# A change to a kernel

A Trainium2 kernel in raw Bass. Each change is traced through the code before it is run; then its result is given, and at the end why.

## The inputs

From the reference program:

~~~python
kernel_name = 'mk_decoder_preln_d1_seqx_r4_682b52'
~~~

The reference program's inputs, by name, type and shape:

~~~text
x: float32 [8, 512, 256]
ctx_1024: float32 [8, 64, 256]
mask_BxSxS2_if1: int32 [8, 512, 64]
L0_attn_w_qkv: float32 [768, 256]
L0_attn_w_out: float32 [256, 256]
L0_xattn_Wq: float32 [256, 256]
L0_xattn_bq: float32 [256]
L0_xattn_Wk: float32 [256, 256]
L0_xattn_bk: float32 [256]
L0_xattn_Wv: float32 [256, 256]
L0_xattn_bv: float32 [256]
L0_xattn_Wo: float32 [256, 256]
L0_xattn_bo: float32 [256]
L0_ffn_Wqkv: float32 [768, 256]
L0_ffn_bqkv: float32 [768]
L0_ffn_Wo: float32 [256, 256]
L0_ffn_bo: float32 [256]
L0_ffn_g1: float32 [256]
L0_ffn_be1: float32 [256]
L0_ffn_g2: float32 [256]
L0_ffn_be2: float32 [256]
L0_ffn_Wg: float32 [8, 256]
L0_ffn_W1: float32 [8, 256, 1024]
L0_ffn_b1: float32 [8, 1024]
L0_ffn_W2: float32 [8, 1024, 256]
L0_ffn_b2: float32 [8, 256]
~~~

## The kernel

This version passes the check below. Parts that the changes do not touch are left out, as marked.

~~~python
from contextlib import ExitStack
from dataclasses import dataclass
from itertools import islice
import concourse.bass as bass
from concourse import mybir
F32 = mybir.dt.float32
BF16 = mybir.dt.bfloat16
I32 = mybir.dt.int32
U32 = mybir.dt.uint32
ALU = mybir.AluOpType
ACT = mybir.ActivationFunctionType
AX = mybir.AxisListType
P = 128
B, S, D = 8, 512, 256
KD = D // P
TILES = S // P
# ... lines 17 to 35 left out
        self.sem = ctx.enter_context(nc.semaphore(name))
        self.per, self.ahead = per, ahead
    def count(self, n, k):
        return n * self.per + (k + self.ahead)
# ... lines 40 to 47 left out
def wait_apart(eng, passed, sem, value):
    eng.wait_ge(sem, value)
    eng.sem_inc(passed.sem, 1)
# ... lines 51 to 67 left out
FRONT_FILLS = ["xT0", "xT1", "q0", "k0", "q1", "k1", "shiftA", "v0", "v1"]
FILLS = ["s3", "oT0", "oT1", "xT0", "xT1", "out0", "out1", "q0", "k0", "xT2_0", "xT2_1", "q2_0", "q2_1", "s0",
         "q1", "shiftB", "k1", "s1", "shiftT2", "s2", "shiftA", "ctxT", "k2", "v2", "out2_0", "out2_1", "v0", "v1"]
FIRST_FILLS = [f for f in FILLS if f not in CROSS_FILLS]
LAST_FILLS = ["s3", "oT0", "oT1", "out0", "out1", "xT2_0", "xT2_1", "q2_0", "q2_1", "s0", "shiftB", "s1", "shiftT2",
              "ctxT", "k2", "s2"]
HELD_FILLS = {"held_v2": "v2", "held_out2_0": "out2_0", "held_out2_1": "out2_1"}
END_FILLS = ["s3", "oT0", "oT1", "out0", "out1", "held_v2", "xT2_0", "xT2_1", "q2_0", "q2_1", "shiftT2",
                 "held_out2_0", "held_out2_1", "out2_0", "out2_1"]
PROJECTIONS = ("q0", "k0", "q1", "k1")
HALF = HEADS // 2
# ... lines 79 to 82 left out
CROSS_MAX, HALF_MAX = 2 * TILES, len(HALF_ORDER)
# ... lines 84 to 89 left out
def attention_program(nc, t, mem, later_loads, x_in, group_loaded, x2_stored, waits_passed):
    ctx = ExitStack()
    with ctx:
        def sb(name, shape, dt=F32):
            return ctx.enter_context(nc.sbuf_tensor(name, shape, dt))
# ... lines 95 to 115 left out
        half = sb("half", [P, TILES])
        eps = sb("eps", [P, TILES])
# ... lines 118 to 141 left out
        probs = sb("probs", [P, 2, GROUP_COLS])
# ... lines 143 to 242 left out
        passed, pool_passed, sp_passed = waits_passed
# ... lines 244 to 295 left out
        def work_claim(pe, n, name):
            order = work_order(n)
            j = order.index(name)
            if j >= 2:
                pe.wait_ge(*released(n, order[j - 2]))
            elif order is not FRONT_FILLS:
                pe.wait_ge(*released(n - 1, (work_order(n - 1) if isinstance(n, int) else FILLS)[j - 2]))
            return work_bank(n, name)
        def work_take(eng, n, name):
            eng.wait_ge(work_full.sem, work_filled(n, name))
            return work_bank(n, name)
# ... lines 307 to 1015 left out
                def keep_warm(bank, count):
                    for _ in range(count):
                        nc.tensor.matmul(bank, ident[:, :], mask_qk[:, :, :].rearrange("p a k -> p (a k)"), start=True, stop=True,
                                         skip_group_check=True)
# ... lines 1020 to 1152 left out
                def output(n, name, src, w, ready=None):
                    if ready and name[-1] == "0":
                        pe.wait_ge(ready.sem, ready.count(n, KD))
                    ps = work_claim(pe, *held(n, name))
                    i = int(name[-1])
                    for c in (2 * i, 2 * i + 1):
                        for tile in range(KD):
                            mm = nc.tensor.matmul(ps[:, (c % 2) * D:(c % 2 + 1) * D], src[:, tile, c * P:(c + 1) * P],
                                                  w[:, tile, :], start=(tile == 0 and c % 2 == 0),
                                                  stop=(tile == KD - 1), skip_group_check=True)
                    mm.then_inc(work_full.sem, 1)
# ... lines 1164 to 1514 left out
REGION = B * S + P
SPARE_TILES = 10
ROW = D + 4
NO_TOKEN = float(1 << 20)
E, DF = 8, 1024
KF = DF // P
MH, MD = 4, 64
M_SCALE = MD ** -0.5
POS = 16
NGROUPS = S // (TILES * POS)
# ... lines 1525 to 1534 stand in the diff
OPENING_FILLS = [f for f in MIX_FILLS if f not in ROUTE_FILLS]
CLOSING_FILLS = ["out0", "out1", "out2", "out3"]
QUADS, QUAD = 4, 32
BLOCKS = TILES * MH
# ... lines 1539 to 1582 left out
def first_steps(ctx, nc):
    return FirstSteps(ctx.enter_context(nc.sbuf_tensor("e_row", [P, UNROLL, ROW], F32)),
                      ctx.enter_context(nc.sbuf_tensor("e_w1_now", [P, 2, KD, DF], F32)),
                      [Signal(ctx, nc, f"e_row_loaded{u}", 16) for u in range(UNROLL)],
                      Signal(ctx, nc, "e_w1_ready", KD))
def mixing_program(nc, t, mem, consts, keep, ahead, x_in, group_loaded, x2_stored, waits_passed):
    ctx = ExitStack()
    with ctx:
        def sb(name, shape, dt=F32):
            return ctx.enter_context(nc.sbuf_tensor(name, shape, dt))
# ... lines 1593 to 1600 left out
        ones16 = sb("ones16", [P, P], BF16)
        b_qs = sb("m_b_qs", [P, KD])
        half = sb("m_half", [P, TILES])
        eps = sb("m_eps", [P, TILES])
# ... lines 1605 to 1609 left out
        moments1 = sb("m_moments1", [P, TILES, 2])
        veps1 = sb("m_veps1", [P, TILES])
        rstd1 = sb("m_rstd1", [P, TILES])
# ... lines 1613 to 1617 left out
        gate_sums = sb("m_gate_sums", [P, 3, E])
        logit = sb("m_logit", [P, 4, TILES, E])
        w_o_back = ahead.w1_now[:, 0, 1, 0:KD * D].rearrange("p (j n) -> p j n", j=KD)
        ones = ahead.w1_now[:, 0, 1, KD * D:KD * D + P]
        qT = ahead.w1_now[:, 1, 0, :].rearrange("p (k s) -> p k s", k=KD)
        kT = ahead.w1_now[:, 1, 1, :].rearrange("p (k s) -> p k s", k=KD)
        least = sb("m_least", [P, 2, BLOCKS // 2])
        probs = sb("m_probs", [P, 2, BLOCKS // 2, QUAD])
# ... lines 1626 to 1629 left out
        mixed = sb("m_mixed", [P, TILES, GATED])
        rows = sb("m_rows", [P, 2, TILES, ROW])
        best = sb("m_best", [P, TILES])
        is_best = sb("m_is_best", [P, TILES, E])
        order = sb("m_order", [P, TILES, E])
        first = sb("m_first", [P, TILES])
        chosen = sb("m_chosen", [P, TILES, E], BF16)
        place = sb("m_place", [P, TILES, E])
        own_place = sb("m_own_place", [P, TILES, E])
        slot_f = sb("m_slot_f", [P, TILES])
# ... lines 1640 to 1658 stand in the diff
        ln_stats = signal("m_ln_stats", TILES)
        ln_moments = signal("m_ln_moments", TILES)
        ln_veps = signal("m_ln_veps", 1)
# ... lines 1662 to 1664 left out
        ln1_stats = route_signal("m_ln1_stats", TILES)
        ln1_moments = route_signal("m_ln1_moments", TILES)
        ln1_veps = route_signal("m_ln1_veps", 1)
        ln1_rstd = route_signal("m_ln1_rstd", 1)
        ln1_scaled = route_signal("m_ln1_scaled", TILES)
        y_ready = route_signal("m_y_ready", TILES)
# ... lines 1671 to 1685 left out
        mixed_ready = route_signal("m_mixed_ready", TILES)
# ... lines 1687 to 1690 left out
        logit_steps = route_signal("m_logit_steps", 4)
        choice_steps = route_signal("m_choice_steps", 4)
        chosen_ready = route_signal("m_chosen_ready", 1)
        own_place_ready = route_signal("m_own_place_ready", 1)
        slot_f_ready = route_signal("m_slot_f_ready", 1)
        slot_ready = route_signal("m_slot_ready", 1)
        next_row_ready = route_signal("m_next_row_ready", 1, 1)
        place_ready = route_signal("m_place_ready", 1, 1)
        next_row_kept = route_signal("m_next_row_kept", 1, 1)
# ... lines 1700 to 1702 left out
        tables = signal("m_tables", 0)
        mask_made = signal("m_mask_made", 0)
        weights_loaded = signal("m_weights_loaded", 0)
        passed, pool_passed, _ = waits_passed
        def released(n, name):
            kind, k = name.rstrip("0123"), int(name[-1]) if name[-1] in "0123" else 0
            sig, count = {
                "xT": (xT_ready, KD + k + 1), "q": (q_ready, KD + k + 1), "k": (k_ready, KD + k + 1),
                "v": (v_ready, TILES + k + 1), "out": (mixed_ready, k + 1), "ranks": (next_row_ready, k + 1),
                "ranks_held": (next_row_ready, 0),
# ... lines 1713 to 1719 stand in the diff
                n, name = NGROUPS, "ranks_held"
            return sum(len(work_order(m)) for m in range(-1, n)) + work_order(n).index(name) + 1
        def work_bank(n, name):
            return ps_work[:, (work_filled(n, name) + 1) % 2, :]
        def work_claim(pe, n, name):
            if name == "ranks" and n == NGROUPS - 1:
                n, name = NGROUPS, "ranks_held"
            order = work_order(n)
            j = order.index(name)
            if j >= 2:
                pe.wait_ge(*released(n, order[j - 2]))
            elif n >= 0:
                pe.wait_ge(*released(n - 1, work_order(n - 1)[j - 2]))
            return work_bank(n, name)
        def work_take(eng, n, name):
            eng.wait_ge(work_full.sem, work_filled(n, name))
            return work_bank(n, name)
# ... lines 1737 to 1744 stand in the diff
                def load_x(m):
                    for s in range(B):
                        sp.dma_start(x_in[s:P:B, :, :],
                                     t["x2_groups"][m, s].rearrange("(c i) d -> i c d", i=POS)).then_inc(x_loaded.sem, 16)
                def load_expert(e):
                    for k in range(KD):
                        sp.dma_start(keep["w1"][:, k, bass.ds(e * DF, DF)],
                                     t["e_w1"][e, k * P:(k + 1) * P, :]).then_inc(weights_loaded.sem, 16)
# ... lines 1753 to 1759 stand in the diff
                for n in range(-1, NGROUPS - 1):
                    sp.wait_ge(xT_ready.sem, xT_ready.next(n, KD))
                    load_expert(n + 1)
                    if n < NGROUPS - 3:
# ... lines 1764 to 1770 stand in the diff
            @block.gpsimd
            def _(pool):
                nc.gpsimd.memset(half[:, :], -0.5).then_inc(consts_set.sem, 1)
                nc.gpsimd.memset(eps[:, :], EPS).then_inc(consts_set.sem, 1)
                nc.gpsimd.memset(ones16[:, :], 1.0).then_inc(consts_set.sem, 1)
# ... lines 1776 to 1778 left out
                nc.gpsimd.tensor_scalar(b_qs[:, :], b_q[:, :], M_SCALE, None, ALU.mult).then_inc(consts_set.sem, 1)
# ... lines 1780 to 1789 left out
                def ln_first(m):
                    layernorm_rstd(nc, pool, moments, veps, eps[:, :], half[:, :], rstd, ln_moments, ln_veps, ln_rstd, m)
                def bias(n, half_):
                    pool.wait_ge(ln_done.sem, ln_done.count(n, TILES))
# ... lines 1794 to 1818 stand in the diff
                        sent = rows_sent[(n - 1) % 2]
                        wait_apart(pool, pool_passed, sent.sem, sent.count((n - 1) // 2, 0))
                    wait_apart(pool, pool_passed, token_next.sem, token_next.count(n, 0))
                    nc.gpsimd.tensor_copy(rows[:, (n - 1) % 2, :, D], token[:, :]).then_inc(token_written.sem, 1)
# ... lines 1823 to 1831 stand in the diff
                            in_=rows[:, (n - 1) % 2, c, :], in_offset=None).then_inc(rows_sent[(n - 1) % 2].sem, 16)
                def iteration(n, ahead=True, more=True):
                    if ahead:
                        for h in range(2):
                            if n > 0:
# ... lines 1837 to 1845 stand in the diff
                        number_rows(n)
                ln_first(0)
# ... lines 1848 to 1854 left out
                for n in range(2, NGROUPS):
                    iteration(n, ahead=n < NGROUPS - 1, more=n < NGROUPS - 2)
                    send_rows(n - 1)
# ... lines 1858 to 1865 stand in the diff
            def _(dve):
                def ln_statistics(m):
                    if isinstance(m, int) and m == 0:
# ... lines 1869 to 1878 left out
                def shift_scores(n):
                    dve.wait_ge(scores_full.sem, scores_full.count(n, 1))
                    ps = ps_scores[:, :, 0:BLOCKS // 2 * QUAD].rearrange("p o (b k) -> p o b k", k=QUAD)
                    nc.vector.tensor_reduce(least[:, :, :], ps, AX.X, ALU.max, negate=True).then_inc(least_ready.sem, 1)
                    dve.wait_ge(least_ready.sem, least_ready.count(n, 1))
                    nc.vector.tensor_tensor(probs[:, :, :, :], ps, least[:, :, :].unsqueeze(3).broadcast_to(wide_blocks),
                                            ALU.add).then_inc(shifted_ready.sem, 1)
# ... lines 1886 to 1895 left out
                def turn(n):
# ... lines 1897 to 1899 left out
                    nc.vector.transpose(probsT[:, :, :, :].rearrange("p a b k -> p (a b k)"),
                                        probs[:, :, :, :].rearrange("p a b k -> p (a b k)")).then_inc(turned.sem, 1)
                def mix(n, i):
                    if i == 0:
                        dve.wait_ge(xnb_ready.sem, xnb_ready.count(n, 0))
                    if i == 0:
                        dve.wait_ge(gate_kept.sem, gate_kept.count(n, 0))
                    ps = work_take(dve, n, f"out{i}")
                    nc.vector.tensor_tensor(mixed[:, i, :], ps[:, 0:GATED], xnb[:, (n - 1) % 2, i, :], ALU.add
                                            ).then_inc(mixed_ready.sem, 1)
                def make_gates():
                    for k in range(KD):
                        scaled_by_norm = w_qkv[:, k, 3 * D:3 * D + E]
                        nc.vector.tensor_scalar(scaled_by_norm, w_g[:, k, :], g1_column[:, k:k + 1], None, ALU.mult).then_inc(gates_made.sem, 1)
                        nc.vector.tensor_scalar(gates[:, k, 0, :], w_g[:, k, :], g1_column[:, k:k + 1], None, ALU.mult).then_inc(gates_made.sem, 1)
                        nc.vector.tensor_scalar(gates[:, k, 1, :], w_g[:, k, :], be1_column[:, k:k + 1], None, ALU.mult).then_inc(gates_made.sem, 1)
                        nc.vector.tensor_scalar(gates[:, k, 2, :], w_g[:, k, :], g1_column[:, k:k + 1], b_o_column[:, k:k + 1],
                                                ALU.mult, ALU.mult).then_inc(gates_made.sem, 1)
                def keep_gate(n):
                    dve.wait_ge(v_ready.sem, v_ready.count(n, TILES))
                    if n == 0:
# ... lines 1921 to 1986 stand in the diff
                    if route:
                        mix(n, 1)
                        if not closing:
                            mix(n, 2)
                    normalise(n)
                    if closing:
                        turn(n)
                        mix(n, 2)
                    if route:
                        mix(n, 3)
                    if not closing:
# ... lines 1998 to 2059 stand in the diff
                ln_statistics(1)
                ln_apply(1)
                for n in range(NGROUPS):
                    iteration(n, more=n < NGROUPS - 2)
                last_route(NGROUPS)
                step_tables()
            @block.scalar
            def _(act):
                def exps(n):
                    act.wait_ge(shifted_ready.sem, shifted_ready.count(n, 1))
                    nc.scalar.activation(probs[:, :, :, :], probs[:, :, :, :], ACT.Exp).then_inc(exp_done.sem, 1)
# ... lines 2071 to 2136 left out
            def _(pe):
# ... lines 2138 to 2179 left out
                def keep_warm(count):
                    for _ in range(count):
                        nc.tensor.matmul(ps_scores[:, 0, :], ident[:, :], before[:, :].unsqueeze(1).broadcast_to([P, TILES, P]),
                                         start=True, stop=True, skip_group_check=True)
# ... lines 2184 to 2202 left out
                def heads(n):
# ... lines 2204 to 2207 left out
                    for c in range(TILES):
                        for tile in range(KD):
                            for odd in range(2):
                                h = 2 * tile + odd
                                col = QUAD * (TILES * tile + c)
                                for r in range(QUADS):
                                    keys = slice(QUAD * r, QUAD * (r + 1))
                                    mm = nc.tensor.matmul(ps_heads[MD * odd:MD * (odd + 1), r, col:col + QUAD],
# ... lines 2216 to 2223 stand in the diff
                        for tile in range(KD):
# ... lines 2225 to 2241 stand in the diff
                def iteration(n, project=True, route=True):
                    if project:
                        features(n)
                    if route:
                        output(n)
# ... lines 2247 to 2255 left out
                pe.sem_inc(next_row_ready.sem, 1)
                pe.sem_inc(place_ready.sem, 1)
# ... lines 2258 to 2266 left out
                pe.wait_ge(gates_ready.sem, 3)
                scores(0)
                iteration(0, route=False)
# ... lines 2270 to 2284 stand in the diff
def expert_program(nc, t, mem, identf, keep, ahead, waits_passed):
    ctx = ExitStack()
    with ctx:
        def sb(name, shape, dt=F32):
            return ctx.enter_context(nc.sbuf_tensor(name, shape, dt))
# ... lines 2290 to 2294 left out
        half = sb("e_half", [P, 1])
        eps = sb("e_eps", [P, 1])
# ... lines 2297 to 2303 left out
        summed = sb("e_summed", [P, 2, D])
# ... lines 2305 to 2332 left out
        passed, pool_passed, _ = waits_passed
# ... lines 2334 to 2484 left out
                def output(i, u):
                    j, s = i * UNROLL + u, u % 2
                    e = expert_of(pe, j)
                    pe.wait_ge(hT_ready.sem, hT_ready.count(j, KF))
                    for f in range(KF):
                        mm = nc.tensor.matmul(ps_out[:, s, 0:D], hT[:, s, f, :], w2[:, bass.ds(e * KF * D + f * D, D)],
                                              start=(f == 0), stop=(f == KF - 1))
                    mm.then_inc(out_full.sem, 1)
# ... lines 2493 to 2504 left out
def decoder_block(nc, t):
# ... lines 2506 to 2509 left out
    with ExitStack() as ctx:
        ps_ab = ctx.enter_context(nc.psum_tensor("ps_ab", [P, 4, 512], F32))
        mem = {name: ctx.enter_context(nc.psum_tensor(name, [P, 2, 512], F32)) for name in ("ps_c", "ps_d")}
        mem.update(ps_ab=ps_ab, ps_a=ps_ab[:, 0:2, :], ps_b=ps_ab[:, 2:4, :])
# ... lines 2514 to 2520 left out
        keep = {name: ctx.enter_context(nc.sbuf_tensor("keep_" + name, shape, F32)) for name, shape in shapes.items()}
        for name in ("row_table", "expert_table"):
            keep[name] = ctx.enter_context(nc.sbuf_tensor("keep_" + name, [P, TABLE], I32))
        ahead = first_steps(ctx, nc)
        mixing_program(nc, t, mem, consts, keep, ahead, x_in, group_loaded, x2_stored, waits_passed)
        expert_program(nc, t, mem, consts["identf"], keep, ahead, waits_passed)
def constants():
# ... lines 2528 to 2530 left out
    own = np.where(i[None, :] <= i[:, None], 0, NEG)
    previous = np.where(i[None, :] > i[:, None], 0, NEG)
    first = np.where(i[None, :] < PREFIX, 0, previous)
# ... lines 2534 to 2538 left out
    sel_head = np.zeros((P, MH, P))
    for h in range(MH):
        sel_head[[h, MH + h], h] = 1
    e = np.arange(E)
    fp32 = {
        "c_identity": eye, "c_prefix_rows": prefix_rows, "c_prefix_ones": prefix_ones,
# ... lines 2545 to 2553 stand in the diff
        "c_mask_kq": np.concatenate([own.T, first.T, own.T, previous.T, own.T], 1),
        "c_mask_prefix": np.broadcast_to(np.where(i % 32 < PREFIX, 0, NEG)[:, None], (P, 256)), "c_sel_head": sel_head,
        "c_mask_pos": np.where(i[:, None] % POS == i % POS, 0, NEG), "c_before": i[:, None] < i,
    }
    out = {k: np.ascontiguousarray(v, np.float32) for k, v in fp32.items()}
    out.update({k: np.ascontiguousarray(np.asarray(v, np.float32)).astype(mybir.dt.np(BF16)) for k, v in bf16.items()})
# ... lines 2560 to 2592 left out
~~~

## The check

Each version is built for the chip and then run in the instruction-level simulator with its race detector on. The run must end, and the outputs must be finite and agree with the reference within bounds. A version can fail by a data race, a semaphore race, a deadlock, NaN or inf, wrong values, a read of memory that it has not written, or a refusal by the build. The simulator fills memory that was never written with NaN and refuses most reads of bytes that still belong to an earlier tile.

## Change 1, to the kernel above

~~~diff
--- before.py
+++ after.py
@@ -1525,10 +1525,11 @@
 STEPS = B * S // P + E - 1
 TABLE = STEPS + 2
 CONSTS_SET = 5
-TABLE_STEPS = 14
-WEIGHT_LOADS = 16 * (2 + E * (KD + 1))
+ROW_STEPS = 9
+TABLE_STEPS = 11
+WEIGHT_LOADS = 16 * (1 + E * (KD + 1))
 ROUTE_FILLS = ["out0", "out1", "out2", "out3", "ranks"]
-HALVES_FILLS = ["out0", "out1", "ranks_held", "out2", "out3", "ranks0", "ranks1"]
+LAST_FILLS_MIX = ["out0", "out1", "out2", "out3", "ranks_held", "ranks"]
 GATED = D + E
 PROJECT_FILLS = ["xT0", "xT1", "q0", "q1", "k0", "k1", "v0", "v1", "v2", "v3"]
 MIX_FILLS = ["xT0", "xT1", "out0", "out1", "out2", "out3", "q0", "q1", "k0", "k1", "v0", "v1", "v2", "v3", "ranks"]
@@ -1640,19 +1641,15 @@
         slot = sb("m_slot", [P, 2, TILES], U32)
         next_row = sb("m_next_row", [P, 2, E])
         token = sb("m_token", [P, TILES])
-        tile_rows = sb("m_tile_rows", [P, 64])
-        counts = sb("m_counts", [P, E])
-        tiles_of = sb("m_tiles_of", [P, E])
-        tiles_upto_all = sb("m_tiles_upto_all", [P, E, E])
-        tiles_upto = sb("m_tiles_upto", [P, E])
+        counts = sb("m_counts", [P, E], I32)
+        rows_of_expert = sb("m_rows_of_expert", [P, E], I32)
+        rows_upto_all = sb("m_rows_upto_all", [P, E, E])
+        rows_upto = sb("m_rows_upto", [P, E])
+        skipped = sb("m_skipped", [P, E])
         expert_f = sb("m_expert_f", [P, TABLE])
-        step0 = sb("m_step0", [P, TABLE])
-        row_a = sb("m_row_a", [P, TABLE])
-        row_b = sb("m_row_b", [P, TABLE])
-        row_f = sb("m_row_f", [P, TABLE])
-        tile_need = probs[:, :, :, :].rearrange("p a b k -> p (a b k)").rearrange("p (e k) -> p e k", e=E)
+        row_skip = sb("m_row_skip", [P, TABLE])
         gone = probsT[:, :, :, :].rearrange("p a b k -> p (a b k)")[:, 0:TABLE * E].rearrange("p (j e) -> p j e", e=E)
-        passed_tiles = qT[:, 0, 0:TABLE * E].rearrange("p (j e) -> p j e", e=E)
+        skips_of = qT[:, 0, 0:TABLE * E].rearrange("p (j e) -> p j e", e=E)
         ps_heads, ps_scores, ps_work = mem["ps_ab"], mem["ps_c"], mem["ps_d"]
         consts_set = signal("m_consts_set", 0)
         x_loaded = signal("m_x_loaded", 16 * B, -16 * B)
@@ -1713,7 +1710,7 @@
             }[kind]
             return sig.sem, sig.count(n, count)
         def work_order(n):
-            special = {-1: PROJECT_FILLS, 0: OPENING_FILLS, NGROUPS - 1: CLOSING_FILLS, NGROUPS: HALVES_FILLS}
+            special = {-1: PROJECT_FILLS, 0: OPENING_FILLS, NGROUPS - 1: CLOSING_FILLS, NGROUPS: LAST_FILLS_MIX}
             return special.get(n, MIX_FILLS) if isinstance(n, int) else MIX_FILLS
         def work_filled(n, name):
             if name == "ranks" and n == NGROUPS - 1:
@@ -1737,8 +1734,6 @@
         def all_rows_written(eng):
             for sent in rows_sent:
                 eng.wait_ge(sent.sem, sent.count(NGROUPS // 2, 0))
-        def post_norm_parts(n):
-            return (slice(0, 2), slice(2, TILES)) if isinstance(n, int) and n == NGROUPS else (slice(0, TILES),)
         with nc.Block() as block:
             @block.sync
             def _(sp):
@@ -1753,7 +1748,6 @@
                     sp.dma_start(keep["w2"][:, bass.ds(e * KF * D, KF * D)].rearrange("p (j d) -> p j d", j=KF),
                                  t["e_w2"][e].rearrange("(j p) d -> p j d", p=P)).then_inc(weights_loaded.sem, 16)
                 sp.dma_start(keep["b1"][:, :], t["e_b1"]).then_inc(weights_loaded.sem, 16)
-                sp.dma_start(tile_rows[:, :], t["c_tile_rows"]).then_inc(weights_loaded.sem, 16)
                 sp.wait_ge(x2_stored.sem, x2_stored.count(B, 16))
                 sp.wait_ge(ln_done.sem, ln_done.count(0, TILES))
                 load_x(1)
@@ -1764,7 +1758,7 @@
                         sp.wait_ge(ln_done.sem, ln_done.count(n, 3 * TILES))
                         load_x(n + 3)
                 sp.wait_ge(weights_loaded.sem, WEIGHT_LOADS)
-                sp.wait_ge(tables.sem, TABLE_STEPS)
+                sp.wait_ge(tables.sem, ROW_STEPS)
                 all_rows_written(sp)
                 for j in range(2):
                     ahead.load_row(t, sp, keep, j, j)
@@ -1794,25 +1788,25 @@
                     own = slice(2 * half_, 2 * half_ + 2)
                     nc.gpsimd.tensor_tensor(xnb[:, n % 2, own, 0:D], xn[:, own, :], b_o[:, :].unsqueeze(1).broadcast_to([P, 2, D]),
                                             ALU.add).then_inc(xnb_ready.sem, 1)
-                def post_norm_rstd(n, k, own):
-                    pool.wait_ge(ln1_moments.sem, ln1_moments.count(n, own.stop))
-                    nc.gpsimd.tensor_tensor(veps1[:, own], moments1[:, own, 1], eps[:, own], ALU.add).then_inc(ln1_veps.sem, 1)
-                    pool.wait_ge(ln1_veps.sem, ln1_veps.count(n, k + 1))
-                    nc.gpsimd.tensor_tensor(rstd1[:, own], veps1[:, own], half[:, own], ALU.pow).then_inc(ln1_rstd.sem, 1)
-                def logits(n, k, own):
-                    wide = [P, own.stop - own.start, E]
-                    pool.wait_ge(mixed_ready.sem, mixed_ready.count(n, own.stop))
-                    nc.gpsimd.tensor_tensor(logit[:, 0, own, :], moments1[:, own, 0:1].broadcast_to(wide),
+                def post_norm_rstd(n):
+                    pool.wait_ge(ln1_moments.sem, ln1_moments.count(n, TILES))
+                    nc.gpsimd.tensor_tensor(veps1[:, :], moments1[:, :, 1], eps[:, :], ALU.add).then_inc(ln1_veps.sem, 1)
+                    pool.wait_ge(ln1_veps.sem, ln1_veps.count(n, 1))
+                    nc.gpsimd.tensor_tensor(rstd1[:, :], veps1[:, :], half[:, :], ALU.pow).then_inc(ln1_rstd.sem, 1)
+                def logits(n):
+                    wide = [P, TILES, E]
+                    pool.wait_ge(mixed_ready.sem, mixed_ready.count(n, TILES))
+                    nc.gpsimd.tensor_tensor(logit[:, 0, :, :], moments1[:, :, 0:1].broadcast_to(wide),
                                             gate_sums[:, 0:1, :].broadcast_to(wide), ALU.mult).then_inc(logit_steps.sem, 1)
-                    pool.wait_ge(logit_steps.sem, logit_steps.count(n, 4 * k + 1))
-                    nc.gpsimd.tensor_tensor(logit[:, 1, own, :], mixed[:, own, D:GATED], logit[:, 0, own, :],
+                    pool.wait_ge(logit_steps.sem, logit_steps.count(n, 1))
+                    nc.gpsimd.tensor_tensor(logit[:, 1, :, :], mixed[:, :, D:GATED], logit[:, 0, :, :],
                                             ALU.subtract).then_inc(logit_steps.sem, 1)
-                    pool.wait_ge(logit_steps.sem, logit_steps.count(n, 4 * k + 2))
-                    pool.wait_ge(ln1_rstd.sem, ln1_rstd.count(n, k + 1))
-                    nc.gpsimd.tensor_tensor(logit[:, 2, own, :], logit[:, 1, own, :], rstd1[:, own].unsqueeze(2).broadcast_to(wide),
+                    pool.wait_ge(logit_steps.sem, logit_steps.count(n, 2))
+                    pool.wait_ge(ln1_rstd.sem, ln1_rstd.count(n, 1))
+                    nc.gpsimd.tensor_tensor(logit[:, 2, :, :], logit[:, 1, :, :], rstd1[:, :].unsqueeze(2).broadcast_to(wide),
                                             ALU.mult).then_inc(logit_steps.sem, 1)
-                    pool.wait_ge(logit_steps.sem, logit_steps.count(n, 4 * k + 3))
-                    nc.gpsimd.tensor_tensor(logit[:, 3, own, :], logit[:, 2, own, :], gate_sums[:, 1:2, :].broadcast_to(wide),
+                    pool.wait_ge(logit_steps.sem, logit_steps.count(n, 3))
+                    nc.gpsimd.tensor_tensor(logit[:, 3, :, :], logit[:, 2, :, :], gate_sums[:, 1:2, :].broadcast_to(wide),
                                             ALU.add).then_inc(logit_steps.sem, 1)
                 def number_rows(n):
                     if n >= 3:
@@ -1823,9 +1817,9 @@
                     wait_apart(pool, pool_passed, token_written.sem, token_written.count(n, 1))
                     nc.gpsimd.tensor_scalar(token[:, :], token[:, :], float(TILES * POS), None,
                                             ALU.add).then_inc(token_next.sem, 1)
-                def send_rows(n, tiles=range(TILES), part=0):
+                def send_rows(n, tiles=range(TILES)):
                     wait_apart(pool, pool_passed, y_ready.sem, y_ready.count(n, TILES))
-                    wait_apart(pool, pool_passed, slot_ready.sem, slot_ready.count(n, part + 1))
+                    wait_apart(pool, pool_passed, slot_ready.sem, slot_ready.count(n, 1))
                     for c in tiles:
                         nc.gpsimd.indirect_dma_start(
                             out=t["sorted"], out_offset=bass.IndirectOffsetOnAxis(ap=slot[:, (n - 1) % 2, c:c + 1], axis=0),
@@ -1837,9 +1831,8 @@
                                 pool.wait_ge(mixed_ready.sem, mixed_ready.count(n, 2 * h + 2))
                             bias(n + 1, h)
                     if n > 0:
-                        for k, own in enumerate(post_norm_parts(n)):
-                            post_norm_rstd(n, k, own)
-                            logits(n, k, own)
+                        post_norm_rstd(n)
+                        logits(n)
                     if more:
                         ln_first(n + 2)
                     if n > 0:
@@ -1858,8 +1851,7 @@
                 send_rows(NGROUPS - 1, (0, 1))
                 iteration(NGROUPS, ahead=False, more=False)
                 send_rows(NGROUPS - 1, (2, 3))
-                for part in range(2):
-                    send_rows(NGROUPS, (2 * part, 2 * part + 1), part)
+                send_rows(NGROUPS)
                 for sent in rows_sent:
                     pool.wait_ge(sent.sem, sent.count(NGROUPS // 2, 0))
             @block.vector
@@ -1921,66 +1913,66 @@
                         dve.wait_ge(gates_ready.sem, 3)
                     nc.vector.tensor_tensor(xnb[:, n % 2, :, D:GATED], v[:, :, D:GATED],
                                             gate_sums[:, 2:3, :].broadcast_to([P, TILES, E]), ALU.add).then_inc(gate_kept.sem, 1)
-                def post_norm_statistics(n, own):
-                    dve.wait_ge(mixed_ready.sem, mixed_ready.count(n, own.stop))
-                    for c in range(own.start, own.stop):
+                def post_norm_statistics(n):
+                    dve.wait_ge(mixed_ready.sem, mixed_ready.count(n, TILES))
+                    for c in range(TILES):
                         nc.vector.bn_stats(stats1[:, c, :], mixed[:, c, 0:D]).then_inc(ln1_stats.sem, 1)
-                    wait_apart(dve, passed, ln1_stats.sem, ln1_stats.count(n, own.stop))
-                    for c in range(own.start, own.stop):
+                    wait_apart(dve, passed, ln1_stats.sem, ln1_stats.count(n, TILES))
+                    for c in range(TILES):
                         nc.vector.bn_aggr(moments1[:, c, :], stats1[:, c, :]).then_inc(ln1_moments.sem, 1)
-                def post_norm_scale(n, own):
-                    dve.wait_ge(ln1_moments.sem, ln1_moments.count(n, own.stop))
-                    for c in range(own.start, own.stop):
+                def post_norm_scale(n):
+                    dve.wait_ge(ln1_moments.sem, ln1_moments.count(n, TILES))
+                    for c in range(TILES):
                         nc.vector.scalar_tensor_tensor(mixed[:, c, 0:D], mixed[:, c, 0:D], moments1[:, c, 0:1], g1[:, :],
                                                        ALU.subtract, ALU.mult).then_inc(ln1_scaled.sem, 1)
-                def post_norm_apply(n, k, own):
-                    dve.wait_ge(ln1_rstd.sem, ln1_rstd.count(n, k + 1))
-                    dve.wait_ge(ln1_scaled.sem, ln1_scaled.count(n, own.stop))
+                def post_norm_apply(n):
+                    dve.wait_ge(ln1_rstd.sem, ln1_rstd.count(n, 1))
+                    dve.wait_ge(ln1_scaled.sem, ln1_scaled.count(n, TILES))
                     if n >= 3:
                         sent = rows_sent[(n - 1) % 2]
                         dve.wait_ge(sent.sem, sent.count((n - 1) // 2, 0))
-                    for c in range(own.start, own.stop):
+                    for c in range(TILES):
                         nc.vector.scalar_tensor_tensor(rows[:, (n - 1) % 2, c, 0:D], mixed[:, c, 0:D], rstd1[:, c:c + 1], be1[:, :],
                                                        ALU.mult, ALU.add).then_inc(y_ready.sem, 1)
-                def choose(n, own, part):
-                    wide = [P, own.stop - own.start, E]
-                    dve.wait_ge(logit_steps.sem, logit_steps.count(n, 4 * part + 4))
-                    own_logit = logit[:, 3, own, :]
-                    nc.vector.tensor_reduce(best[:, own], own_logit, AX.X, ALU.max).then_inc(choice_steps.sem, 1)
-                    dve.wait_ge(choice_steps.sem, choice_steps.count(n, 4 * part + 1))
-                    nc.vector.tensor_tensor(is_best[:, own, :], own_logit, best[:, own].unsqueeze(2).broadcast_to(wide),
+                def choose(n):
+                    wide = [P, TILES, E]
+                    dve.wait_ge(logit_steps.sem, logit_steps.count(n, 4))
+                    own_logit = logit[:, 3, :, :]
+                    nc.vector.tensor_reduce(best[:, :], own_logit, AX.X, ALU.max).then_inc(choice_steps.sem, 1)
+                    dve.wait_ge(choice_steps.sem, choice_steps.count(n, 1))
+                    nc.vector.tensor_tensor(is_best[:, :, :], own_logit, best[:, :].unsqueeze(2).broadcast_to(wide),
                                             ALU.is_equal).then_inc(choice_steps.sem, 1)
-                    dve.wait_ge(choice_steps.sem, choice_steps.count(n, 4 * part + 2))
-                    nc.vector.tensor_tensor(order[:, own, :], is_best[:, own, :], descending[:, :].unsqueeze(1).broadcast_to(wide),
+                    dve.wait_ge(choice_steps.sem, choice_steps.count(n, 2))
+                    nc.vector.tensor_tensor(order[:, :, :], is_best[:, :, :], descending[:, :].unsqueeze(1).broadcast_to(wide),
                                             ALU.mult).then_inc(choice_steps.sem, 1)
-                    dve.wait_ge(choice_steps.sem, choice_steps.count(n, 4 * part + 3))
-                    nc.vector.tensor_reduce(first[:, own], order[:, own, :], AX.X, ALU.max).then_inc(choice_steps.sem, 1)
-                    dve.wait_ge(choice_steps.sem, choice_steps.count(n, 4 * part + 4))
-                    nc.vector.tensor_tensor(chosen[:, own, :], order[:, own, :], first[:, own].unsqueeze(2).broadcast_to(wide),
+                    dve.wait_ge(choice_steps.sem, choice_steps.count(n, 3))
+                    nc.vector.tensor_reduce(first[:, :], order[:, :, :], AX.X, ALU.max).then_inc(choice_steps.sem, 1)
+                    dve.wait_ge(choice_steps.sem, choice_steps.count(n, 4))
+                    nc.vector.tensor_tensor(chosen[:, :, :], order[:, :, :], first[:, :].unsqueeze(2).broadcast_to(wide),
                                             ALU.is_equal).then_inc(chosen_ready.sem, 1)
-                def slots(n, own, part, name):
-                    wide = [P, own.stop - own.start, E]
-                    bank = work_take(dve, n, name)
+                def slots(n):
+                    wide = [P, TILES, E]
+                    bank = work_take(dve, n, "ranks")
                     ps, totals = bank[:, 0:TILES * E].rearrange("p (c e) -> p c e", c=TILES), bank[:, TILES * E:(TILES + 1) * E]
-                    dve.wait_ge(next_row_kept.sem, next_row_kept.count(n, part))
-                    nc.vector.tensor_tensor(place[:, own, :], ps[:, own, :], next_row[:, 0, :].unsqueeze(1).broadcast_to(wide),
+                    dve.wait_ge(next_row_kept.sem, next_row_kept.count(n, 0))
+                    nc.vector.tensor_tensor(place[:, :, :], ps, next_row[:, 0, :].unsqueeze(1).broadcast_to(wide),
                                             ALU.add).then_inc(place_ready.sem, 1)
                     nc.vector.tensor_tensor(next_row[:, 1, :], totals, next_row[:, 0, :], ALU.add).then_inc(next_row_ready.sem, 1)
-                    dve.wait_ge(place_ready.sem, place_ready.count(n, part + 1))
-                    nc.vector.tensor_tensor(own_place[:, own, :], place[:, own, :], chosen[:, own, :],
+                    dve.wait_ge(place_ready.sem, place_ready.count(n, 1))
+                    nc.vector.tensor_tensor(own_place[:, :, :], place[:, :, :], chosen[:, :, :],
                                             ALU.mult).then_inc(own_place_ready.sem, 1)
-                    dve.wait_ge(own_place_ready.sem, own_place_ready.count(n, part + 1))
-                    nc.vector.tensor_reduce(slot_f[:, own], own_place[:, own, :], AX.X, ALU.add).then_inc(slot_f_ready.sem, 1)
-                    dve.wait_ge(slot_f_ready.sem, slot_f_ready.count(n, part + 1))
-                    nc.vector.tensor_copy(slot[:, (n - 1) % 2, own], slot_f[:, own]).then_inc(slot_ready.sem, 1)
-                    dve.wait_ge(next_row_ready.sem, next_row_ready.count(n, part + 1))
+                    dve.wait_ge(own_place_ready.sem, own_place_ready.count(n, 1))
+                    nc.vector.tensor_reduce(slot_f[:, :], own_place[:, :, :], AX.X, ALU.add).then_inc(slot_f_ready.sem, 1)
+                    dve.wait_ge(slot_f_ready.sem, slot_f_ready.count(n, 1))
+                    nc.vector.tensor_copy(slot[:, (n - 1) % 2, :], slot_f[:, :]).then_inc(slot_ready.sem, 1)
+                    dve.wait_ge(next_row_ready.sem, next_row_ready.count(n, 1))
                     nc.vector.tensor_copy(next_row[:, 0, :], next_row[:, 1, :]).then_inc(next_row_kept.sem, 1)
                 def iteration(n, more=True):
                     route = n > 0
                     shift_scores(n)
                     closing = n == NGROUPS - 1
                     if n > 1:
-                        slots(n - 1, whole, 0, "ranks")
+                        slots(n - 1)
                     if route:
                         mix(n, 0)
                     sum_up(n)
@@ -1998,62 +1990,67 @@
                         turn(n)
                     keep_gate(n)
                     if route:
-                        post_norm_statistics(n, whole)
+                        post_norm_statistics(n)
                     if more:
                         ln_statistics(n + 2)
                     if route:
-                        post_norm_scale(n, whole)
-                        post_norm_apply(n, 0, whole)
-                        choose(n, whole, 0)
+                        post_norm_scale(n)
+                        post_norm_apply(n)
+                    if route and not closing:
+                        choose(n)
                     if more:
                         ln_apply(n + 2)
                 def last_route(n):
-                    first_half, second_half = post_norm_parts(n)
-                    for k, own in enumerate((first_half, second_half)):
-                        for c in range(own.start, own.stop):
-                            mix(n, c)
-                        if k == 0:
-                            slots(n - 1, whole, 0, "ranks")
-                        post_norm_statistics(n, own)
-                        post_norm_scale(n, own)
-                        post_norm_apply(n, k, own)
-                    for k, own in enumerate((first_half, second_half)):
-                        choose(n, own, k)
-                        slots(n, own, k, f"ranks{k}")
+                    dve.wait_ge(logit_steps.sem, logit_steps.count(n - 1, 2))
+                    dve.wait_ge(y_ready.sem, y_ready.count(n - 1, TILES))
+                    mix(n, 0)
+                    mix(n, 1)
+                    choose(n - 1)
+                    mix(n, 2)
+                    mix(n, 3)
+                    post_norm_statistics(n)
+                    slots(n - 1)
+                    post_norm_scale(n)
+                    post_norm_apply(n)
+                    choose(n)
+                    slots(n)
                 def step_tables():
                     done = 0
                     def then(instruction):
                         nonlocal done
                         done += 1
                         instruction.then_inc(tables.sem, 1)
-                        dve.wait_ge(tables.sem, done)
-                    dve.wait_ge(next_row_kept.sem, next_row_kept.count(NGROUPS, 2))
-                    dve.wait_ge(weights_loaded.sem, WEIGHT_LOADS)
-                    then(nc.vector.tensor_tensor(counts[:, :], next_row[:, 0, :], region0[:, :], ALU.subtract))
-                    wide = [P, E, 64]
-                    then(nc.vector.tensor_tensor(tile_need[:, :, :], counts[:, :].unsqueeze(2).broadcast_to(wide),
-                                                 tile_rows[:, :].unsqueeze(1).broadcast_to(wide), ALU.is_gt))
-                    then(nc.vector.tensor_reduce(tiles_of[:, :], tile_need[:, :, :], AX.X, ALU.add))
+                        return done
+                    last_row = next_row[:, 0, :]
+                    dve.wait_ge(next_row_kept.sem, next_row_kept.count(NGROUPS, 1))
+                    counted = then(nc.vector.scalar_tensor_tensor(counts[:, :], last_row, float(P - 1), region0[:, :],
+                                                                  ALU.add, ALU.subtract))
+                    dve.wait_ge(tables.sem, counted)
+                    padded = then(nc.vector.tensor_scalar(rows_of_expert[:, :], counts[:, :], -P, None, ALU.bitwise_and))
+                    dve.wait_ge(tables.sem, padded)
                     wide = [P, E, E]
-                    then(nc.vector.tensor_tensor(tiles_upto_all[:, :, :], tiles_of[:, :].unsqueeze(1).broadcast_to(wide),
-                                                 upto[:, :].rearrange("p (a b) -> p a b", a=E), ALU.mult))
-                    then(nc.vector.tensor_reduce(tiles_upto[:, :], tiles_upto_all[:, :, :], AX.X, ALU.add))
+                    added = then(nc.vector.tensor_tensor(rows_upto_all[:, :, :], rows_of_expert[:, :].unsqueeze(1).broadcast_to(wide),
+                                                         upto[:, :].rearrange("p (a b) -> p a b", a=E), ALU.mult))
+                    then(nc.vector.tensor_scalar(skipped[:, :], rows_of_expert[:, :], -1.0, float(REGION), ALU.mult, ALU.add))
+                    dve.wait_ge(tables.sem, added)
+                    summed = then(nc.vector.tensor_reduce(rows_upto[:, :], rows_upto_all[:, :, :], AX.X, ALU.add))
+                    dve.wait_ge(tables.sem, summed)
                     wide = [P, TABLE, E]
-                    then(nc.vector.tensor_tensor(gone[:, :, :], steps[:, :].unsqueeze(2).broadcast_to(wide),
-                                                 tiles_upto[:, :].unsqueeze(1).broadcast_to(wide), ALU.is_ge))
-                    then(nc.vector.tensor_reduce(expert_f[:, :], gone[:, :, :], AX.X, ALU.add))
-                    then(nc.vector.tensor_tensor(passed_tiles[:, :, :], gone[:, :, :],
-                                                 tiles_of[:, :].unsqueeze(1).broadcast_to(wide), ALU.mult))
-                    then(nc.vector.tensor_reduce(step0[:, :], passed_tiles[:, :, :], AX.X, ALU.add))
-                    then(nc.vector.tensor_tensor(row_a[:, :], steps[:, :], step0[:, :], ALU.subtract))
-                    then(nc.vector.tensor_scalar(row_b[:, :], row_a[:, :], float(P), None, ALU.mult))
-                    then(nc.vector.scalar_tensor_tensor(row_f[:, :], expert_f[:, :], float(REGION), row_b[:, :],
-                                                        ALU.mult, ALU.add))
-                    then(nc.vector.tensor_copy(keep["row_table"][:, :], row_f[:, :]))
+                    passed_by = then(nc.vector.tensor_tensor(gone[:, :, :], steps[:, :].unsqueeze(2).broadcast_to(wide),
+                                                             rows_upto[:, :].unsqueeze(1).broadcast_to(wide), ALU.is_ge))
+                    dve.wait_ge(tables.sem, passed_by)
+                    skips = then(nc.vector.tensor_tensor(skips_of[:, :, :], gone[:, :, :],
+                                                         skipped[:, :].unsqueeze(1).broadcast_to(wide), ALU.mult))
+                    dve.wait_ge(tables.sem, skips)
+                    moved = then(nc.vector.tensor_reduce(row_skip[:, :], skips_of[:, :, :], AX.X, ALU.add))
+                    dve.wait_ge(tables.sem, moved)
+                    placed = then(nc.vector.tensor_tensor(keep["row_table"][:, :], steps[:, :], row_skip[:, :], ALU.add))
+                    assert placed == ROW_STEPS
+                    counted = then(nc.vector.tensor_reduce(expert_f[:, :], gone[:, :, :], AX.X, ALU.add))
+                    dve.wait_ge(tables.sem, counted)
                     then(nc.vector.tensor_scalar(keep["expert_table"][:, :], expert_f[:, :], float(E - 1), None, ALU.min))
                     assert done == TABLE_STEPS
                 nc.vector.tensor_copy(next_row[:, 0, :], region0[:, :]).then_inc(next_row_kept.sem, 1)
-                whole = slice(0, TILES)
                 make_gates()
                 ln_statistics(0)
                 ln_apply(0)
@@ -2216,8 +2213,8 @@
                                                           v[keys, c, MD * h:MD * (h + 1)], probsT[keys, odd, KD * c + tile, :],
                                                           start=True, stop=True, skip_group_check=True)
                     mm.then_inc(heads_full.sem, 1)
-                def output(n, tiles=range(TILES)):
-                    for c in tiles:
+                def output(n):
+                    for c in range(TILES):
                         ps = work_claim(pe, n, f"out{c}")
                         if c == 0:
                             pe.wait_ge(oT_ready.sem, oT_ready.count(n, 0))
@@ -2225,17 +2222,17 @@
                             mm = nc.tensor.matmul(ps[:, 0:GATED], oT[:, tile, c * P:(c + 1) * P], w_o[:, tile, :],
                                                   start=(tile == 0), stop=(tile == KD - 1), skip_group_check=True)
                         mm.then_inc(work_full.sem, 1)
-                def ranks(n, own=slice(0, TILES), part=0, name="ranks"):
-                    ps = work_claim(pe, n, name)
-                    pe.wait_ge(chosen_ready.sem, chosen_ready.count(n, part + 1))
-                    nc.tensor.matmul(ps[:, own.start * E:own.stop * E], before[:, :], chosen[:, own, :].rearrange("p c e -> p (c e)"),
+                def ranks(n):
+                    ps = work_claim(pe, n, "ranks")
+                    pe.wait_ge(chosen_ready.sem, chosen_ready.count(n, 1))
+                    nc.tensor.matmul(ps[:, 0:TILES * E], before[:, :], chosen[:, :, :].rearrange("p c e -> p (c e)"),
                                      start=True, stop=False, skip_group_check=True)
-                    for c in range(own.start, own.stop - 1):
-                        later = own.stop - 1 - c
-                        mm = nc.tensor.matmul(ps[:, (c + 1) * E:own.stop * E].rearrange("p (c e) -> p c e", e=E), ones16[:, :],
+                    for c in range(TILES - 1):
+                        later = TILES - 1 - c
+                        mm = nc.tensor.matmul(ps[:, (c + 1) * E:TILES * E].rearrange("p (c e) -> p c e", e=E), ones16[:, :],
                                               chosen[:, c, :].unsqueeze(1).broadcast_to([P, later, E]), start=False,
                                               stop=True, skip_group_check=True)
-                    for c in range(own.start, own.stop):
+                    for c in range(TILES):
                         mm = nc.tensor.matmul(ps[:, TILES * E:(TILES + 1) * E], ones16[:, :], chosen[:, c, :], start=False,
                                               stop=True, skip_group_check=True)
                     mm.then_inc(work_full.sem, 1)
@@ -2270,15 +2267,12 @@
                 for n in range(1, NGROUPS - 1):
                     iteration(n)
                 iteration(NGROUPS - 1, project=False)
-                output(NGROUPS, (0, 1))
+                output(NGROUPS)
                 ranks(NGROUPS - 1)
-                output(NGROUPS, (2, 3))
                 pe.wait_ge(shifted_ready.sem, shifted_ready.count(NGROUPS, 0))
-                keep_warm(32)
-                ranks(NGROUPS, slice(0, 2), 0, "ranks0")
-                keep_warm(5)
-                ranks(NGROUPS, slice(2, TILES), 1, "ranks1")
-                keep_warm(36)
+                keep_warm(28)
+                ranks(NGROUPS)
+                keep_warm(46)
 UNROLL = 4
 ROUNDS = -(-STEPS // UNROLL)
 LAST_STEPS = STEPS - UNROLL * (ROUNDS - 1)
@@ -2545,9 +2539,8 @@
         "c_ctx_rows": i[:, None] // CTX == odd,
         "c_descending": np.broadcast_to(E - e, (P, E)), "c_region0": np.broadcast_to(e * REGION, (P, E)),
         "c_token0": (i // POS * S + i % POS)[:, None] + POS * np.arange(TILES),
-        "c_tile_rows": np.broadcast_to(P * np.arange(64), (P, 64)),
         "c_upto": np.broadcast_to((e[None, :] <= e[:, None]).reshape(-1), (P, E * E)),
-        "c_steps": np.broadcast_to(np.arange(TABLE), (P, TABLE)),
+        "c_steps": np.broadcast_to(P * np.arange(TABLE), (P, TABLE)),
     }
     bf16 = {
         "c_identity16": eye, "c_mask_qk": np.stack([np.concatenate([p, own], 1) for p in (first, previous)], 1),
~~~

### Trace

1. Hunks in order.
 - Constants: ROW_STEPS 9, TABLE_STEPS 11, WEIGHT_LOADS one DMA smaller, LAST_FILLS_MIX replaces HALVES_FILLS.
 - Buffers: `counts` and `rows_of_expert` become I32; `skipped`, `row_skip` and `rows_upto` are new; `tile_rows` and `row_a` are among those dropped. `skips_of` lies on qT.
 - `work_order(8)` and `post_norm_parts` change or go.
 - SP: the `tile_rows` load goes, and SP waits `tables` at 9.
 - Pool: statistics, logits and sends of group 8 become whole.
 - DVE: the same; `choose(7)` moves to `last_route`; `step_tables` is rewritten and loses its `weights_loaded` wait.
 - PE: one output(8), ranks(7), one ranks(8), different keep_warm counts.
 - Constants: `c_tile_rows` is removed and `c_steps` is scaled by P.

2. Weight count. The printed loads are KD per expert for w1, one per expert for w2, and one b1. That is E*(KD+1)+1 DMAs, each adding 16. The formula 16*(1+E*(KD+1)) equals this, so SP neither hangs nor leaves early.

3. PSUM work banks. NGROUPS = 512/64 = 8. Fills before group 8 are 10 (n=-1), 10 (n=0), 6*15 = 90 (n=1..6) and 4 (n=7), so 114. Group 8 gives out0..out3 = 115..118, ranks_held = 119, ranks = 120. PE issues output(8), ranks(7), ranks(8), and ranks(7) maps to ranks_held, so issue order matches the numbering. The bank is (fill+1)%2: out0 0, out1 1, out2 0, out3 1, held 0, ranks 1. Held waits for `mixed_ready` of out2 and ranks for that of out3, each the previous owner of its bank. For held and ranks, PE's reuse of a bank that DVE reads is closed by `pe.wait_ge(*released(n, order[j - 2]))`.

4. Can the new DVE order lock up? DVE in `last_route(8)` waits for logit step 2 of group 7, which pool issues in iteration(7) before any send of group 7. It then does mix 0 and mix 1, choose(7), mix 2 and mix 3. PE needs mixes 0 and 1 for out2 and out3, and `chosen_ready` (7) plus mix 2 for ranks(7). All of these come before `slots(7)`. Pool sits in `send_rows(7, (0,1))` until `slot_ready` (7). DVE reaches slots(7) after statistics(8), which asks nothing of pool. Only after slots(7) does DVE wait for `ln1_rstd` (8), and pool makes that once released. Then come logits(8), choose(8), PE ranks(8) and slots(8). There is no cycle.

5. Does mix(8,0) overwrite `mixed` while pool still reads it for group 7? The gate columns are read only by logit step 2, and the new line `dve.wait_ge(logit_steps.sem, logit_steps.count(n - 1, 2))` waits for exactly that. The 0:D columns are read by apply(7), covered by the `y_ready` wait.

6. `moments1` is overwritten by bn_aggr(8). Pool reads it for veps(7) and logit step 1, both completed before step 2 because pool waits on `ln1_veps` and step 1. `rstd1` is rewritten by pool after `ln1_moments` (8). DVE's apply(7) had finished by the `y_ready` wait, and pool's step 3 was waited on before step 4.

7. Does logits(8) overwrite `logit[:, 3]` before choose(7) reads it? Pool first waits `mixed_ready` count(8,4). Mix 3 is issued after choose(7), whose two logit readers were waited on through `choice_steps`. That orders the overwrite.

8. `chosen`: choose(8) follows slots(7), which waits `work_full` for fill 119, set by the last matmul of ranks(7). PE is then finished with the old values. Slots(8) waits `next_row_kept` count(8,0), supplied by slots(7). Every reader in the chain (`place`, `own_place`, `slot_f`, `slot`) has a wait at count 1 on a signal advanced once per group.

9. `rows` and `slot`. Group 7 uses half 0 and group 8 half 1. Apply(7) waits `rows_sent[0]` count(3,0), for groups 1, 3, 5. Apply(8) waits `rows_sent[1]` count(3,0), for groups 2, 4, 6, which pool sent before iteration(8). Each slot write follows the matching apply. Sends 7 and 8 give each half its fourth group, as the final waits at NGROUPS//2 expect.

10. Table step numbers: counts 1, padded 2, product 3, skipped 4, summed 5, gone 6, skips 7, moved 8, row table 9, expert_f 10, expert table 11. Both constants match. `skipped` (4) is read at 7, after waits for 5 and 6. `gone` (6) is read at 7 and 10 after its wait. `expert_f` waits for 10. All increments come from one strict-FIFO queue, so SP's wait at 9 cannot be met before the row table is written. The printed early row load needs only that table; the body of load_row is not shown.

11. Arithmetic. count+127 AND -128 rounds up: 0 gives 0, 1 gives 128, 128 gives 128, 129 gives 256. Values stay below 2^24 and are whole, so the I32 conversion is exact. `gone` tests 128j against cumulative padded rows, equivalent to the earlier tile comparison. The row is 128j + sum over passed experts of (4224 - padded) = e*4224 + 128*(j - tiles passed). With all eight passed it equals the former tail row as well, and the expert is clamped at 7.

12. Operand rules. The AND reads and writes int32 SBUF with an integer immediate; the Trainium skill's page on DVE scalar operands says raw-bit mode passes stream bits unconverted and takes the immediate as a 32-bit pattern. The other steps are arithmetic; the product step mixes int32 and fp32 inputs, each converted on read. How the builder encodes a Python -128 is not printed, so a small risk remains. `gone` needs 41*8 = 328 elements: probsT has 512 and qT's row 512.

13. Lost wait. `weights_loaded` is no longer awaited by DVE, which now reads no newly loaded buffer. SP still waits for it before the block ends. Any other engine that fills `w1_now` from keep["w1"] inside the block could have relied on DVE's wait through `tables`. Those ACT lines are left out, so nothing can be concluded about them; this is the largest residual risk.

14. keep_warm writes only ps_scores, after `shifted_ready` count(8,0) shows DVE's last read complete. Ranks(8) starts its bank with start=True and fills disjoint columns, with later matmuls accumulating as in each earlier group. SBUF use shrinks.

15. Weighing: no printed line yields a fault. The riskiest new access is mix(8,0) over `mixed` ahead of choose(7), closed by the logit-step-2 wait and the `y_ready` wait. What is left is the unseen reader of the loaded weights (a data race if unguarded) and, behind it, the immediate's encoding. The forecast is a pass.

Verdict before the run: it passes the check (chance of passing: 80 in 100).

### Result

The version passed the check.

## Why change 1 passed

A near version failed with a data race:

~~~text
RaceCondition: Single-core race (core 0)
WRITE(m_mixed) without proper synchronization with prior op READ(m_mixed) which is DVE instruction #1471, but this WRITE is only synchronized with DVE instructions through #1470.
[cut]
~~~

From that version to this one:

~~~diff
--- before.py
+++ after.py
@@ -1526,6 +1526,6 @@
 TABLE = STEPS + 2
 CONSTS_SET = 5
-ROW_STEPS = 10
-TABLE_STEPS = 12
+ROW_STEPS = 9
+TABLE_STEPS = 11
 WEIGHT_LOADS = 16 * (1 + E * (KD + 1))
 ROUTE_FILLS = ["out0", "out1", "out2", "out3", "ranks"]
@@ -1642,7 +1642,6 @@
         next_row = sb("m_next_row", [P, 2, E])
         token = sb("m_token", [P, TILES])
-        counts = sb("m_counts", [P, E])
-        beyond = sb("m_beyond", [P, E])
-        rows_of_expert = sb("m_rows_of_expert", [P, E])
+        counts = sb("m_counts", [P, E], I32)
+        rows_of_expert = sb("m_rows_of_expert", [P, E], I32)
         rows_upto_all = sb("m_rows_upto_all", [P, E, E])
         rows_upto = sb("m_rows_upto", [P, E])
@@ -2004,4 +2003,5 @@
                 def last_route(n):
                     dve.wait_ge(logit_steps.sem, logit_steps.count(n - 1, 2))
+                    dve.wait_ge(y_ready.sem, y_ready.count(n - 1, TILES))
                     mix(n, 0)
                     mix(n, 1)
@@ -2024,9 +2024,8 @@
                     last_row = next_row[:, 0, :]
                     dve.wait_ge(next_row_kept.sem, next_row_kept.count(NGROUPS, 1))
-                    then(nc.vector.tensor_tensor(counts[:, :], last_row, region0[:, :], ALU.subtract))
-                    counted = then(nc.vector.tensor_scalar(beyond[:, :], last_row, float(P - 1), float(P), ALU.add, ALU.mult))
+                    counted = then(nc.vector.scalar_tensor_tensor(counts[:, :], last_row, float(P - 1), region0[:, :],
+                                                                  ALU.add, ALU.subtract))
                     dve.wait_ge(tables.sem, counted)
-                    padded = then(nc.vector.scalar_tensor_tensor(rows_of_expert[:, :], counts[:, :], float(P - 1), beyond[:, :],
-                                                                 ALU.add, ALU.subtract))
+                    padded = then(nc.vector.tensor_scalar(rows_of_expert[:, :], counts[:, :], -P, None, ALU.bitwise_and))
                     dve.wait_ge(tables.sem, padded)
                     wide = [P, E, E]
~~~

The riskiest spot is the reuse of `mixed` when group 8's mixes overtake group 7's choice. `post_norm_apply(7)` reads `mixed[:, c, 0:D]` on DVE, and `mix(8, 0)` then writes `mixed[:, 0, :]` on the same queue.

In the kernel before the change, `choose` stood between them: its `choice_steps` waits on later DVE instructions also covered the earlier apply reads. Moving `choose(n - 1)` behind mixes 0 and 1 removes that cover. The wait on `logit_steps` protects the gate columns read by Pool, but says nothing of the apply.

The near version had only that wait. Its message names a WRITE of `m_mixed` against a DVE READ, #1471, with cover only through #1470. The pair is likely `mix(8, 0)` against the first apply read, since `ln1_scaled` covers the scale instructions just before it.

`dve.wait_ge(y_ready.sem, y_ready.count(n - 1, TILES))` covers all four apply reads. The deciding rule comes from the message: queue order on one engine does not count as synchronisation for this write after read. The Trainium skill measures a same-engine read-after-write hazard on DVE, not this direction; a chip run was not run.

The trace in hindsight. Step 5 decided it: it named the last reader of each column range of `mixed` and gave each its own wait, `logit_steps` for the gate columns and `y_ready` for columns 0:D. Step 1's list slips, since `rows_of_expert` is a new buffer in this change and does not become I32 from another type. The recounts hold: 114 fills before group 8, fills 115 to 120, table steps 9 and 11, 41*8 = 328 elements. Step 13 rested on left-out ACT lines and step 12 on how the builder encodes -128. The pass settles both for the build and simulator; on the chip they are not run.

To carry over. When a block with completion waits is moved later on a DVE queue, list the earlier reads those waits also covered, and check that each buffer overwritten in the gap still has a wait on its last reader, same engine included.
